# A change to a kernel

A Trainium2 kernel in raw Bass. Each change is traced through the code before it is run; then its result is given, and at the end why.

## The inputs

From the reference program:

~~~python
kernel_name = 'mk_lm_tower_d1_tok_ids2048_r4_551424'
~~~

The reference program's inputs, by name, type and shape:

~~~text
x: int32 [4, 512]
L0_tok_W: float32 [32000, 512]
L0_tok_delta_values: float32 [32768]
L0_tok_token_indices: int32 [64]
L0_attn_norm_w: float32 [512]
L0_attn_in_proj_w: float32 [6448, 512]
L0_attn_conv_w: float32 [3072, 4]
L0_attn_conv_b: float32 [3072]
L0_attn_dt_bias: float32 [48]
L0_attn_A_log: float32 [48]
L0_attn_D_param: float32 [48]
L0_attn_inner_norm_w: float32 [3072]
L0_attn_out_proj_w: float32 [512, 3072]
L0_attn_conv_state: float32 [1, 3072, 3]
L0_attn_ssm_state: float32 [1, 48, 128, 64]
L0_ffn_w1: float32 [2048, 512]
L0_ffn_g1: float32 [512]
L0_ffn_w2: float32 [2048, 512]
L0_ffn_g2: float32 [512]
L0_ffn_w3: float32 [512, 2048]
L0_ffn_g3: float32 [2048]
~~~

## The kernel

This version passes the check below. Parts that the changes do not touch are left out, as marked.

~~~python
from contextlib import ExitStack
import numpy as np
import concourse.bass as bass
from concourse import mybir
F32 = mybir.dt.float32
F32R = mybir.dt.float32r
BF16 = mybir.dt.bfloat16
I32 = mybir.dt.int32
ALU = mybir.AluOpType
ACT = mybir.ActivationFunctionType
AX = mybir.AxisListType
P = 128
VOCAB, DIM, TRAINED = 32000, 512, 64
BATCH, SEQ = 4, 512
TOKENS = BATCH * SEQ
TILES = TOKENS // P
KT = DIM // P
HEADS, HEAD, STATE, TAPS = 48, 64, 128, 4
INNER = HEADS * HEAD
GH = 4
GC = GH * HEAD
GROUPS = HEADS // GH
GT = GC // P
CHUNKS = SEQ // P
SLOTS = BATCH * CHUNKS
# ... lines 26 to 31 left out
def newton_rsqrt(eng, sem, count, y, v, t, steps=3):
# ... lines 33 to 44 left out
def embed(nc, d, k):
    with ExitStack() as ctx:
        def sb(name, shape, dt=F32):
            return ctx.enter_context(nc.sbuf_tensor(name, shape, dt))
        def sem(name):
            return ctx.enter_context(nc.semaphore(name))
        id_row = k["b_tok"][0:TRAINED, :, :].rearrange("p t c -> p (t c)").bitcast(I32)
        row_f = k["c_t"][0:TRAINED, :]
        row_wrap = k["cb"][0:TRAINED, :, :].rearrange("p t c -> p (t c)")
# ... lines 54 to 58 left out
        tok = sb("tok", [TRAINED, 1], I32)
        tok_f = sb("tok_f", [TRAINED, 1])
        tok_wrap = sb("tok_wrap", [TRAINED, 1])
        delta = sb("delta", [TRAINED, DIM])
        delta_rest = sb("delta_rest", [TRAINED, DIM])
        delta_parts = sb("delta_parts", [TRAINED, 3, DIM], BF16)
        norm_row = sb("norm_row", [P, DIM])
        stats = sb("stats", [P, TILES, 6])
        mv = sb("mv", [P, TILES, 2])
        names = ("var", "rstd", "ms", "rrms", "tmp_c", "shift")
        var, rstd, ms, rrms, tmp, shift = (sb(n, [P, TILES]) for n in names)
        x1 = sb("x1", [P, 4, DIM])
        resid = sb("resid", [P, 2, DIM])
# ... lines 72 to 78 stand in the diff
        bcd_loaded, bcd_hi_done, stats_ready = sem("em_bcd"), sem("em_bcdhi"), sem("em_stats")
        added, x1_ready, resid_ready, xs_ready = sem("em_added"), sem("em_x1"), sem("em_resid"), sem("em_xs")
        resid_stored = [sem(f"em_stored{i}") for i in range(2)]
        xt_done, hi_done, lo_done = sem("em_xt"), sem("em_hi"), sem("em_lo")
        w_loaded = [sem(f"em_w{i}") for i in range(2)]
        w_summed = sem("em_wsum")
        h0 = k["acc"]
        n_w = 3 * HIDDEN * DIM // P // WCOLS
        QT = TILES // 4
        block = ctx.enter_context(nc.Block())
        @block.sync
        def _(sp):
            sp.dma_start(id_col[:, :], d["id_col"]).then_inc(loaded, 16)
            sp.dma_start(tok[:, :], d["tok"]).then_inc(loaded, 16)
            sp.dma_start(id_row, d["id_row"].partition_broadcast(TRAINED)).then_inc(loaded, 16)
            sp.dma_start(delta[:, :], d["delta"]).then_inc(loaded, 16)
            sp.dma_start(norm_row[:, :], d["norm_w"].partition_broadcast(P)).then_inc(loaded, 16)
            sp.dma_start(k["ident"][:, :], d["ident"]).then_inc(loaded, 16)
# ... lines 97 to 124 left out
        def _(act):
            act.wait_ge(bcd_loaded, 16)
            act.activation(k["bcd_hi"][:, :, :], k["bcd_raw"][:, :, :], ACT.Identity).then_inc(bcd_hi_done, 1)
            def sizes(n):
                act.wait_ge(w_loaded[n % 2], 16 * (n // 2 + 1))
                act.activation(w_raw[:, n % 2, :], w_raw[:, n % 2, :], ACT.Abs,
                               accum_out=k["w_sum"][:, n:n + 1]).then_inc(w_summed, 1)
            def normalised(t):
                if t >= 4:
                    act.wait_ge(xs_ready, t - 3)
                    act.wait_ge(resid_ready, t - 3)
                act.activation(x1[:, t % 4, :], h0[:, t, :], ACT.Identity, scale=rstd[:, t:t + 1],
                               bias=shift[:, t:t + 1]).then_inc(x1_ready, 1)
# ... lines 138 to 151 stand in the diff
        def _(pe):
            pe.wait_ge(hit_ready, 1)
            for t in range(TILES):
                if t >= 4:
                    pe.wait_ge(added, t - 3)
                for i in range(3):
                    last = pe.matmul(p_delta[t % 4][:, :], hit[:, t * P:(t + 1) * P], delta_parts[:, i, :],
                                     start=(i == 0), stop=(i == 2))
# ... lines 160 to 169 stand in the diff
        def _(dve):
            n = 0
            def link(ins):
                nonlocal n
                n += 1
                ins.then_inc(chain, 1)
                dve.wait_ge(chain, n)
            def wrapped(f, wrap, ints):
                link(dve.tensor_copy(f, ints))
                link(dve.tensor_scalar(wrap, f, 0.0, float(VOCAB), ALU.is_lt, ALU.mult))
                link(dve.tensor_tensor(f, f, wrap, ALU.add))
            dve.wait_ge(loaded, 6 * 16)
            wrapped(col_f[:, :], col_wrap[:, :], id_col[:, :])
# ... lines 183 to 201 left out
                    dve.bn_stats(stats[:, t - 1, :], h0[:, t - 1, :]).then_inc(chain, 1)
                    n += 1
            dve.wait_ge(added, TILES)
            link(dve.bn_stats(stats[:, TILES - 1, :], h0[:, TILES - 1, :]))
            for t in range(TILES):
                dve.bn_aggr(mv[:, t, :], stats[:, t, :]).then_inc(chain, 1)
            n += TILES
            dve.wait_ge(chain, n)
            link(dve.tensor_scalar(var[:, :], mv[:, :, 1], EPS_NORM, None, ALU.add))
            n = newton_rsqrt(dve, chain, n, rstd[:, :], var[:, :], tmp[:, :])
            link(dve.tensor_tensor(ms[:, :], rstd[:, :], rstd[:, :], ALU.mult))
            link(dve.tensor_tensor(ms[:, :], ms[:, :], mv[:, :, 1], ALU.mult))
            link(dve.tensor_scalar(ms[:, :], ms[:, :], EPS_RMS, None, ALU.add))
# ... lines 215 to 231 stand in the diff
        def sb(name, shape, dt=F32):
            return ctx.enter_context(nc.sbuf_tensor(name, shape, dt))
        def sem(name):
            return ctx.enter_context(nc.semaphore(name))
        TC = TILES * HEADS
        w_hi, w_lo = k["bcd_hi"], k["bcd_lo"]
        b_t = sb("b_t", [P, TOKENS])
        dt_pre = sb("dt_pre", [HEADS, TOKENS])
        soft = sb("soft", [HEADS, TOKENS])
        cum = sb("cum", [HEADS, TOKENS])
        cum_hi = sb("cum_hi", [HEADS, TOKENS], F32R)
        cum_lo = sb("cum_lo", [HEADS, TOKENS], F32R)
        cum_tok = sb("cum_tok", [P, TC])
        tri = sb("tri", [P, P])
        pick_last = sb("pick_last", [P, P])
# ... lines 247 to 253 stand in the diff
        cols_f = soft[0:10, 2 * GH * P:2 * GH * P + 2 * P].rearrange("r (n c) -> r n c", n=2)
        p_proj = [ctx.enter_context(nc.psum_tensor(f"p_bcd{i}", [P, SEQ], F32)) for i in range(2)]
        p_cb = ctx.enter_context(nc.psum_tensor("p_cb", [P, 4, P], F32))
        p_bt = ctx.enter_context(nc.psum_tensor("p_bt", [P, 4, P], F32))
        p_ct = [ctx.enter_context(nc.psum_tensor(f"p_ct{i}", [P, 512], F32)) for i in range(2)]
        p_cq = [ctx.enter_context(nc.psum_tensor(f"p_cq{i}", [P, 512], F32)) for i in range(2)]
        HC = TC // 2
        loaded, biases = sem("bd_loaded"), sem("bd_biases")
        proj_done, evicted_a, evicted_v = sem("bd_proj"), sem("bd_eva"), sem("bd_evv")
        steps_a, steps_v, consts = sem("bd_sa"), sem("bd_sv"), sem("bd_consts")
        cb_done, cb_masked, bt_done, bt_copied = sem("bd_cb"), sem("bd_cbm"), sem("bd_bt"), sem("bd_btc")
        cum_ready, hi_ready, lo_ready, stored = sem("bd_cum"), sem("bd_hi"), sem("bd_lo"), sem("bd_stored")
        ct_done, tok_ready, cq_done, diff_ready = sem("bd_ct"), sem("bd_tok"), sem("bd_cq"), sem("bd_diff")
        keep_in, zeroed = sem("bd_keep"), sem("bd_zero")
        sizes, mean_done, ln_in, ln_done = sem("bd_sizes"), sem("bd_mean"), sem("bd_lnin"), sem("bd_ln")
        block = ctx.enter_context(nc.Block())
        @block.sync
        def _(sp):
# ... lines 272 to 278 stand in the diff
                sp.dma_start(to, of).then_inc(loaded, 16)
            sp.wait_ge(steps_v, 1)
            sp.dma_start(dt_pre[:, :], d["keep"].partition_broadcast(HEADS)).then_inc(keep_in, 16)
            sp.wait_ge(hi_ready, 1)
            sp.dma_start(d["cum"][0], cum_hi[:, :].bitcast(F32)).then_inc(stored, 16)
            sp.wait_ge(lo_ready, 1)
            sp.dma_start(d["cum"][1], cum_lo[:, :].bitcast(F32)).then_inc(stored, 16)
            sp.wait_ge(stored, 32)
        @block.gpsimd
        def _(pool):
            pool.memset(k["acc"][:, :, :], 0.0).then_inc(zeroed, 1)
        @block.tensor
        def _(pe):
            def project(n, b, j):
# ... lines 293 to 295 left out
                for w, x in ((w_hi, k["x_hi"]), (w_hi, k["x_lo"]), (w_lo, k["x_hi"])):
                    for c in range(KT):
                        last = pe.matmul(p_proj[n % 2][:, :], w[:, c, j * P:(j + 1) * P],
                                         x[:, c, b * SEQ:(b + 1) * SEQ], start=(i == 0), stop=(i == 3 * KT - 1))
                        i += 1
                last.then_inc(proj_done, 1)
# ... lines 302 to 308 left out
            for b in range(BATCH):
                for j in range(2):
                    project(BATCH + 2 * b + j, b, j)
                if b == 1:
                    pe.wait_ge(cum_ready, 1)
                    for t in range(TILES):
                        h, c = t // (TILES // 2), t % (TILES // 2)
                        last = pe.transpose(p_ct[h][:, c * HEADS:(c + 1) * HEADS], cum[:, t * P:(t + 1) * P],
                                            k["ident"][0:HEADS, 0:HEADS])
                    last.then_inc(ct_done, 1)
# ... lines 319 to 323 left out
                for q in range(CHUNKS):
                    at = slice((b * CHUNKS + q) * P, (b * CHUNKS + q + 1) * P)
                    last = pe.matmul(p_cb[:, q, :], b_t[:, at], k["c_t"][:, at], start=True, stop=True)
                last.then_inc(cb_done, 1)
                for q in range(CHUNKS):
                    at = slice((b * CHUNKS + q) * P, (b * CHUNKS + q + 1) * P)
                    last = pe.transpose(p_bt[:, q, :], b_t[:, at], k["ident"][:, :])
                last.then_inc(bt_done, 1)
            pe.wait_ge(tok_ready, 2)
            pe.wait_ge(ln_in, 1)
            for h in range(2):
                last = pe.matmul(p_cq[h][:, 0:HC], pick_last[:, :], cum_tok[:, h * HC:(h + 1) * HC],
                                 start=True, stop=True)
            last.then_inc(cq_done, 1)
        @block.scalar
        def _(act):
            act.wait_ge(biases, 2 * 16)
            act.activation(neg_a[:, :], a_log[:, :], ACT.Exp).then_inc(steps_a, 1)
            for b in range(BATCH):
                at = slice(b * SEQ, (b + 1) * SEQ)
                act.wait_ge(proj_done, b + 1)
# ... lines 345 to 351 stand in the diff
            act.wait_ge(steps_a, 3)
            act.activation(soft[:, :], soft[:, :], ACT.Ln, bias=1.0).then_inc(steps_a, 1)
            act.wait_ge(ln_in, 1)
            act.activation(k["ath"][:, :], den[:, :], ACT.Ln).then_inc(ln_done, 1)
            for b in range(BATCH):
                act.wait_ge(proj_done, BATCH + 2 * b + 1)
                act.activation(b_t[:, b * SEQ:(b + 1) * SEQ], p_proj[0][:, :], ACT.Identity).then_inc(evicted_a, 1)
                if b == 1:
                    act.wait_ge(cum_ready, 1)
                    act.activation(cum_hi[:, :], cum[:, :], ACT.Identity).then_inc(hi_ready, 1)
                act.wait_ge(bt_done, b + 1)
                act.activation(k["b_tok"][:, b * CHUNKS:(b + 1) * CHUNKS, :], p_bt[:, :, :], ACT.Identity
                               ).then_inc(bt_copied, 1)
                if b == 1:
                    act.wait_ge(tok_ready, 2)
                    act.activation(k["e_cum"][:, :], cum_tok[:, :], ACT.Exp)
            act.wait_ge(cq_done, 1)
            for h in range(2):
                act.activation(k["e_all"][:, h * HC:(h + 1) * HC], p_cq[h][:, 0:HC], ACT.Exp).then_inc(steps_a, 1)
            act.wait_ge(diff_ready, 2)
# ... lines 372 to 380 stand in the diff
                              ).then_inc(sizes, 1)
            dve.wait_ge(mean_done, 1)
            dve.tensor_scalar(s3[:, :], p_cq[0][:, 0:3], 1.0 / (HIDDEN * DIM), None, ALU.mult).then_inc(sizes, 1)
            dve.wait_ge(sizes, 2)
            dve.tensor_scalar(k["inv3"][:, :], s3[:, :], EPS_BIT, None, ALU.add).then_inc(sizes, 1)
            dve.tensor_scalar(den[:, :], s3[:, :], -1.0, 1.0, ALU.mult, ALU.add).then_inc(sizes, 1)
            dve.wait_ge(sizes, 4)
            dve.reciprocal(k["inv3"][:, :], k["inv3"][:, :])
            dve.reciprocal(den[:, :], den[:, :]).then_inc(sizes, 1)
            dve.wait_ge(sizes, 5)
            dve.scalar_tensor_tensor(out=den[:, :], in0=s3[:, :], scalar=1.0, in1=den[:, :],
                                     op0=ALU.add, op1=ALU.mult).then_inc(ln_in, 1)
            dve.wait_ge(ln_done, 1)
# ... lines 394 to 400 left out
            def mask_cb(b):
                dve.wait_ge(cb_done, b + 1)
                dve.tensor_tensor(k["cb"][:, b * CHUNKS:(b + 1) * CHUNKS, :], p_cb[:, :, :],
                                  tri[:, :].unsqueeze(1).to_broadcast([P, CHUNKS, P]), ALU.mult
# ... lines 405 to 429 left out
def mixer(nc, d, k):
    with ExitStack() as ctx:
        def sb(name, shape, dt=F32):
            return ctx.enter_context(nc.sbuf_tensor(name, shape, dt))
        def sem(name):
            return ctx.enter_context(nc.semaphore("mx_" + name))
        stage = sb("stage", [P, 2, DIM])
        wi_hi = sb("wi_hi", [P, 2 * GT, KT, P], F32R)
        wi_lo = sb("wi_lo", [P, 2 * GT, KT, P], F32R)
# ... lines 439 to 441 left out
        d_now = sb("d_now", [P, GH])
        all_now = sb("all_now", [P, TILES, GH])
# ... lines 444 to 448 left out
        m_t = sb("m_t", [P, 2, GH, P])
        x_dec = sb("x_dec", [P, GH, HEAD])
        xd = sb("xd", [P, GH, HEAD])
        y = sb("y", [P, 2, GC])
        h_first = sb("h_first", [P, GH, HEAD])
        h_next = sb("h_next", [P, GH, HEAD])
        h_dec = sb("h_dec", [P, GH, HEAD])
# ... lines 456 to 459 left out
        def bank(name, shape):
            return ctx.enter_context(nc.psum_tensor(name, shape, F32))
        p_proj = [bank(f"p_proj{i}", [P, SEQ]) for i in range(2)]
        p_d = bank("p_d", [P, GH, P])
        p_y = bank("p_y", [P, 2, GH, HEAD])
        p_s = bank("p_s", [P, 512])
        p_yt = bank("p_yt", [P, 512])
        p_xt = bank("p_xt", [P, CHUNKS, P])
        p_o = bank("p_o", [P, DIM])
        raw_in = [sem(f"raw_in{i}") for i in range(2)]
        rows_in = [sem(f"rows_in{i}") for i in range(2)]
        h_in = sem("h_in")
        w_hi_done, w_lo_done = sem("w_hi"), sem("w_lo")
        par_done = sem("par")
        tables_done = sem("tables")
        proj_done = sem("proj")
        raw_done, tap_done = sem("raw"), sem("tap")
        conv_done = sem("conv")
        xth_done, zth_done = sem("xth"), sem("zth")
        x_done, z_done = sem("x"), sem("z")
        xt_done, xtok_done = sem("xt"), sem("xtok")
        d_done, e_done, m_done = sem("d"), sem("e"), sem("m")
        y_mm, ys_done, xd_done, yx_done, y_done = sem("y_mm"), sem("ys"), sem("xd"), sem("yx"), sem("y")
        xdec_done, s_done, hdec_done, h_done = sem("xdec"), sem("s"), sem("hdec"), sem("h")
        yt_done, gate_done, ghi_done, glo_done = sem("yt"), sem("gate"), sem("ghi"), sem("glo")
        sq_done, o_done, acc_done = sem("sq"), sem("o"), sem("acc")
        def wait(eng, s, per_group, g, local, unit=1):
            v = count(per_group, g, local)
            if isinstance(v, int) and v <= 0:
                return
            eng.wait_ge(s, v * unit)
        def exists(g, slot):
            return not isinstance(g, int) or 0 <= g * SLOTS + slot < GROUPS * SLOTS
        def groups(eng, body):
            for s in range(-4, SLOTS):
                body(0, s)
            with eng.Fori(1, GROUPS - 1) as g:
                for s in range(SLOTS):
                    body(g, s)
            for s in range(SLOTS + 2):
# ... lines 500 to 506 left out
        block = ctx.enter_context(nc.Block())
        @block.sync
        def _(sp):
# ... lines 510 to 512 left out
            def load_rows(g, s):
                wait(sp, d_done, 16, g, s - 1)
                at = slice((s % SLOTS) * P, (s % SLOTS + 1) * P)
                gg = g + s // SLOTS
                heads = bass.ds(gg * GH, GH)
                sp.dma_start(k["rows"][0:2, s % 2, :].bitcast(F32).rearrange("r (h t) -> r h t", h=GH),
                             d["cum"][:, heads, at]).then_inc(rows_in[s % 2], 16)
                for part in range(2):
                    sp.dma_start(k["cols"][2 + part * GH:2 + (part + 1) * GH, s % 2, :].bitcast(F32),
                                 d["cum"][part, heads, at]).then_inc(rows_in[s % 2], 16)
            def body(g, s):
# ... lines 524 to 534 left out
                if s in (4, 5, 8, 9) and exists(g, SLOTS):
                    j = (4, 5, 8, 9).index(s)
                    load_weights(g, j + 2, d["w_in"][g + 1, j])
                if s == 14 and exists(g, SLOTS):
# ... lines 539 to 543 left out
        def _(pe):
            def split_products(out, w_hi, w_lo, x_hi, x_lo, order=(0, 1, 2)):
                n = len(w_hi)
                for p, k_th in enumerate(order):
                    w, x = ((w_hi, x_hi), (w_hi, x_lo), (w_lo, x_hi))[k_th]
                    for c in range(n):
                        last = pe.matmul(out, w[c], x[c], start=(p == 0 and c == 0),
                                         stop=(p == 2 and c == n - 1))
                return last
            def body(g, s):
                if exists(g, s + 4):
                    i, j, is_x = kind(s)
                    b = i % BATCH
                    if i % BATCH == 0:
                        wait(pe, w_lo_done, 6, g, (6 if i else 0) + j + 1)
                    if is_x:
                        wait(pe, z_done, 8, g, x_count(i - 1, j))
                    else:
                        wait(pe, raw_done, 8, g, x_count(i, j - GT))
                        wait(pe, tap_done, 8, g, x_count(i, j - GT))
                    at = slice(b * SEQ, (b + 1) * SEQ)
                    split_products(p_proj[j % 2][:, :],
                                   [wi_hi[:, j, c, :] for c in range(KT)], [wi_lo[:, j, c, :] for c in range(KT)],
                                   [k["x_hi"][:, c, at] for c in range(KT)], [k["x_lo"][:, c, at] for c in range(KT)]
                                   ).then_inc(proj_done, 1)
                if exists(g, s + 1):
                    wait(pe, e_done, 16, g, s + 1)
# ... lines 571 to 580 stand in the diff
                    if s == 2:
                        wait(pe, w_lo_done, 6, g, 6)
                    o = s % 2
                    split_products(p_o[:, :], [g_hi[:, o, c, :] for c in range(GT)],
                                   [g_lo[:, o, c, :] for c in range(GT)],
                                   [wo_hi[:, c, :] for c in range(GT)], [wo_lo[:, c, :] for c in range(GT)]
                                   ).then_inc(o_done, 1)
                i, q = s // CHUNKS, s % CHUNKS
                if exists(g, s):
                    wait(pe, y_done, 16, g, s)
                    if q == 0:
                        state = h_first
                        if i == 0:
# ... lines 594 to 598 left out
                    at = slice((s % SLOTS) * P, (s % SLOTS + 1) * P)
                    pe.matmul(p_y[:, 1, :, :], k["c_t"][:, at], state[:, :, :], start=True, stop=True)
                    wait(pe, m_done, 16, g, s + 1)
                    for h in range(GH):
                        last = pe.matmul(p_y[:, 0, h, :], m_t[:, s % 2, h, :],
                                         x_tok[:, i % 2, q, h * HEAD:(h + 1) * HEAD], start=True, stop=True)
                    last.then_inc(y_mm, 1)
                if q >= 2 and exists(g, s + 4):
# ... lines 607 to 609 left out
                    for c in range(CHUNKS):
                        last = pe.transpose(p_xt[:, c, :], conv[:, j, c * P:(c + 1) * P], k["ident"][:, :])
                    last.then_inc(xt_done, 1)
                if q < CHUNKS - 1 and exists(g, s):
                    wait(pe, xdec_done, 12, g, state_count(i, q))
                    wait(pe, h_done, 12, g, state_count(i, q) - 1)
                    pe.matmul(p_s[:, 0:GC], k["b_tok"][:, s % SLOTS, :],
                              x_dec[:, :, :].rearrange("p h c -> p (h c)"), start=True, stop=True
                              ).then_inc(s_done, 1)
                if exists(g, s - 1):
                    wait(pe, y_done, 16, g, s)
                    wait(pe, gate_done, 16, g, s - 1)
                    for c in range(GT):
                        last = pe.transpose(p_yt[:, c * P:(c + 1) * P], y[:, (s - 1) % 2, c * P:(c + 1) * P],
                                            k["ident"][:, :])
                    last.then_inc(yt_done, 1)
            groups(pe, body)
        @block.scalar
        def _(act):
            def weight_hi(g, n):
                wait(act, raw_in[n % 2], 3, g, (4 + n) // 2 + 1, 16)
                if n < 2:
                    wait(act, o_done, 16, g, 0)
                    wait(act, par_done, 2, g, 2)
                    act.activation(wo_hi[:, n, :], stage[:, n % 2, :], ACT.Identity,
                                   scale=half[:, 6 * n + 5:6 * n + 6]).then_inc(w_hi_done, 1)
                else:
                    wait(act, proj_done, 16, g, 12 + n - 2 + 1)
                    act.activation(wi_hi[:, n - 2, :, :].rearrange("p c m -> p (c m)"), stage[:, n % 2, :],
                                   ACT.Identity).then_inc(w_hi_done, 1)
            def body(g, s):
# ... lines 641 to 643 left out
                if exists(g, s - 2):
                    wait(act, gate_done, 16, g, s - 1)
                    wait(act, o_done, 16, g, s - 3)
                    act.activation(g_hi[:, s % 2, :, :], gate[:, :, :], ACT.Identity).then_inc(ghi_done, 1)
                if exists(g, s - 1):
# ... lines 649 to 651 left out
                    at = ((s - 1) % SLOTS) * GROUPS + gg
# ... lines 653 to 655 left out
                if exists(g, s + 4):
                    wait(act, proj_done, 16, g, 4 * i + j + 1)
                    if is_x:
                        wait(act, conv_done, 24, g, 3 * x_count(i - 1, j))
                        act.activation(pad[:, j, TAPS - 1:], p_proj[j % 2][:, :], ACT.Identity).then_inc(raw_done, 1)
                        wait(act, par_done, 2, g, 2 * (i // BATCH) + 2)
                        wait(act, xt_done, 8, g, x_count(i - 1, j))
                        act.activation(conv[:, j, :], p_proj[j % 2][:, :], ACT.Identity,
                                       bias=half[:, 6 * j + 4:6 * j + 5], scale=half[:, 6 * j + 3:6 * j + 4]
                                       ).then_inc(tap_done, 1)
                    else:
                        wait(act, gate_done, 16, g, 4 * (i - 1))
                        act.activation(z2[:, i % 2, j - GT, :], p_proj[j % 2][:, :], ACT.Tanh, scale=0.5
                                       ).then_inc(zth_done, 1)
                if exists(g, s + 1):
                    wait(act, d_done, 16, g, s + 2)
                    wait(act, y_mm, 16, g, s)
                    act.activation(m_t[:, (s + 1) % 2, :, :], p_d[:, :, :], ACT.Exp).then_inc(e_done, 1)
                if j in (1, 2) and exists(g, s + 3):
                    wait(act, conv_done, 24, g, 3 * x_count(i, j - 1))
                    wait(act, x_done, 8, g, x_count(i, j - 1) - 1)
                    act.activation(th_x[:, :], conv[:, j - 1, :], ACT.Tanh).then_inc(xth_done, 1)
                if s == 1:
                    for n in range(2):
                        weight_hi(g, n)
                i, q = s // CHUNKS, s % CHUNKS
                if q >= 2 and exists(g, s + 4):
                    j = q - 2
                    wait(act, xt_done, 8, g, x_count(i + 1, j))
                    wait(act, y_mm, 16, g, 4 * i)
                    wait(act, xd_done, 16, g, 4 * i)
                    wait(act, xdec_done, 12, g, 3 * i)
                    act.activation(x_tok[:, (i + 1) % 2, :, j * P:(j + 1) * P], p_xt[:, :, :], ACT.Identity
                                   ).then_inc(xtok_done, 1)
                if 8 <= s < 12 and exists(g, SLOTS):
# ... lines 691 to 693 left out
        def _(dve):
# ... lines 695 to 709 left out
            def tables(g):
                dve.tensor_copy(d_now[:, :], k["d_row"][:, bass.ds(g * GH, GH)]).then_inc(tables_done, 1)
                dve.tensor_copy(all_now[:, :, :], k["e_all"][:, :].rearrange("p (t h) -> p t h", h=HEADS)
                                [:, :, bass.ds(g * GH, GH)]).then_inc(tables_done, 1)
            def per_head(e, t, g):
                return e[:, bass.ds(g * GH + t * HEADS, GH)].unsqueeze(2).to_broadcast([P, GH, HEAD])
            def body(g, s):
# ... lines 717 to 732 left out
                if q < CHUNKS - 1 and exists(g, s):
                    wait(dve, xtok_done, 8, g, x_count(i, GT - 1))
                    wait(dve, s_done, 12, g, state_count(i, q) - 1)
                    dve.tensor_tensor(x_dec[:, :, :],
                                      x_tok[:, i % 2, q, :].rearrange("p (h c) -> p h c", h=GH),
                                      per_head(k["e_rest"], s % SLOTS, g), ALU.mult).then_inc(xdec_done, 1)
# ... lines 739 to 748 left out
                if s > -4 and exists(g, s + 3):
                    if is_x:
                        n = x_count(i, j)
                        wait(dve, raw_done, 8, g, n)
                        wait(dve, par_done, 2, g, 2 * (i // BATCH) + 2)
                        wait(dve, tap_done, 8, g, n)
                        for tap in range(TAPS - 1):
                            wait(dve, conv_done, 24, g, 3 * (n - 1) + tap)
                            dve.scalar_tensor_tensor(out=conv[:, j, :], in0=pad[:, j, tap:tap + SEQ],
                                                     scalar=half[:, 6 * j + tap:6 * j + tap + 1], in1=conv[:, j, :],
                                                     op0=ALU.mult, op1=ALU.add).then_inc(conv_done, 1)
                    else:
                        n = x_count(i, j - GT)
                        wait(dve, zth_done, 8, g, n)
                        dve.scalar_tensor_tensor(out=z2[:, i % 2, j - GT, :], in0=z2[:, i % 2, j - GT, :], scalar=1.0,
                                                 in1=p_proj[j % 2][:, :], op0=ALU.add, op1=ALU.mult
# ... lines 765 to 773 stand in the diff
                    t = s % SLOTS
                    wait(dve, y_mm, 16, g, s + 1)
                    wait(dve, yt_done, 16, g, s - 1)
                    wait(dve, sq_done, 16, g, s - 1)
                    dve.tensor_tensor(yv, p_y[:, 1, :, :], per_head(k["e_cum"], t, g), ALU.mult
                                      ).then_inc(ys_done, 1)
                    if q < CHUNKS - 1:
                        wait(dve, s_done, 12, g, state_count(i, q))
                        wait(dve, hdec_done, 12, g, state_count(i, q))
                        dve.tensor_tensor(h_next[:, :, :], h_dec[:, :, :],
                                          p_s[:, 0:GC].rearrange("p (h c) -> p h c", h=GH), ALU.add
                                          ).then_inc(h_done, 1)
                if exists(g, s - 2):
                    wait(dve, o_done, 16, g, s - 1)
                    t = (s - 2) % SLOTS
# ... lines 789 to 793 left out
                if 8 <= s < 12 and exists(g, SLOTS):
                    weight_lo(g, s - 6)
                if s == 15 and exists(g, SLOTS):
                    tables(g + 1)
                if s == 10 and exists(g, SLOTS):
# ... lines 799 to 803 left out
        def _(pool):
            def per_head(e):
                return e.unsqueeze(2).to_broadcast([P, GH, HEAD])
            def body(g, s):
                if not exists(g, s) or s < 0:
                    return
                i, q, t = s // CHUNKS, s % CHUNKS, s % SLOTS
# ... lines 811 to 814 left out
                pool.tensor_tensor(xd[:, :, :], x_tok[:, i % 2, q, :].rearrange("p (h c) -> p h c", h=GH),
# ... lines 816 to 828 left out
                yv = y[:, s % 2, :].rearrange("p (h c) -> p h c", h=GH)
                pool.tensor_tensor(yv, yv, xd[:, :, :], ALU.add).then_inc(yx_done, 1)
            groups(pool, body)
def ffn(nc, d, k):
    with ExitStack() as ctx:
        def sb(name, shape, dt=F32):
            return ctx.enter_context(nc.sbuf_tensor(name, shape, dt))
        def sem(name):
            return ctx.enter_context(nc.semaphore("ff_" + name))
# ... lines 838 to 842 left out
        tern = sb("tern", [P, 3, KT * HIDDEN], BF16)
# ... lines 844 to 856 left out
        q_t = sb("q_t", [P, 2, 2 * KT, P], BF16)
# ... lines 858 to 867 left out
        def bank(name, shape, dt=F32):
            return ctx.enter_context(nc.psum_tensor(name, shape, dt))
        p1 = [bank(f"p_w1_{i}", [P, DIM]) for i in range(2)]
        p2 = [bank(f"p_w2_{i}", [P, DIM]) for i in range(2)]
        p_q = bank("p_q", [P, 2 * KT, P], BF16)
        p_h = [bank(f"p_h{i}", [P, HH, P], BF16) for i in range(2)]
        p_o = bank("p_out", [P, DIM])
        loaded, first = sem("loaded"), sem("first")
# ... lines 876 to 887 left out
        def wait(eng, s, per_tile, t, local=0, unit=1):
            g, k_th = t
            value = (2 * per_tile * unit) * g + (per_tile * k_th + local) * unit
            if isinstance(value, int) and value <= 0:
                return
            eng.wait_ge(s, value)
# ... lines 894 to 907 left out
        block = ctx.enter_context(nc.Block())
        @block.sync
        def _(sp):
# ... lines 911 to 914 left out
            for n in range(2):
                sp.dma_start(g12[:, n, :], d["g12"][n].partition_broadcast(P)).then_inc(loaded, 16)
            sp.dma_start(g3[:, :], d["g3"].partition_broadcast(P)).then_inc(loaded, 16)
# ... lines 918 to 937 left out
        def _(pe):
            def turn_inputs(t):
                wait(pe, q12_done, 2, t, 2)
                wait(pe, qtc_done, 1, t)
                for w in range(2):
                    for c in range(KT):
                        last = pe.transpose(p_q[:, w * KT + c, :], q12[:, w, c * P:(c + 1) * P], k["ident_b"][:, :])
                last.then_inc(qt_done, 1)
            def turn_hidden(t, half):
                wait(pe, q3_done, 1, t, 1)
                wait(pe, htc_done, 2, t, half - 1)
                for c in range(HH):
                    at = (half * HH + c) * P
                    last = pe.transpose(p_h[half][:, c, :], q3[:, at:at + P], k["ident_b"][:, :])
                last.then_inc(ht_done, 1)
            def up(t, n):
                wait(pe, qtc_done, 1, t, 1)
                wait(pe, h_done, NQ, t, n - 1)
                for w, p in ((0, p1), (1, p2)):
                    for c in range(KT):
                        at = c * HIDDEN + n * DIM
                        last = pe.matmul(p[n % 2][:, :], q_t[:, t[1] % 2, w * KT + c, :], tern[:, w, at:at + DIM],
                                         start=(c == 0), stop=(c == KT - 1))
                last.then_inc(w12_done, 1)
            def down(t):
                wait(pe, res_done, 1, t)
                for c in range(HT):
                    if c % HH == 0:
                        wait(pe, htc_done, 2, t, 1 + c // HH)
                    last = pe.matmul(p_o[:, :], q3_t[:, c, :], tern[:, 2, c * DIM:(c + 1) * DIM],
                                     start=(c == 0), stop=(c == HT - 1))
                last.then_inc(o_done, 1)
# ... lines 970 to 986 left out
        def _(act):
            def squashed(i):
                act.wait_ge(raw_in[i % 2], 16 * (i // 2 + 1))
                act.activation(raw[:, i % 2, :], raw[:, i % 2, :], ACT.Tanh,
                               scale=k["inv3"][:, i // per_w:i // per_w + 1]).then_inc(tanh_done, 1)
# ... lines 992 to 1010 left out
            def body(t):
                back = tile(t, -2)
                for n in range(NQ):
                    if exists(t):
# ... lines 1015 to 1017 left out
                        act.activation(sw[:, n % 2, :], p1[n % 2][:, :], ACT.Silu,
                                       scale=deq12[:, t[1] % 2, 0:1]).then_inc(sw_done, 1)
# ... lines 1020 to 1040 left out
        def _(pool):
            pool.wait_ge(loaded, 3 * 16)
# ... lines 1043 to 1053 left out
        def _(dve):
# ... lines 1055 to 1093 left out
            dve.wait_ge(loaded, 3 * 16)
# ... lines 1095 to 1221 left out
def build(nc, d):
    d = dict(d)
    d["resid"] = nc.dram_tensor("resid_scratch", [TILES, P, DIM], F32, kind="Internal").ap()
    d["cum"] = nc.dram_tensor("cum_scratch", [2, HEADS, TOKENS], F32, kind="Internal").ap()
    with ExitStack() as ctx:
        def sb(name, shape, dt=F32):
            return ctx.enter_context(nc.sbuf_tensor(name, shape, dt))
        TC = TILES * HEADS
        k = {
# ... lines 1231 to 1236 left out
            "ident_b": sb("ident_b", [P, P], BF16),
        }
        with ExitStack() as inner:
            def sbi(name, shape, dt=F32):
                return inner.enter_context(nc.sbuf_tensor(name, shape, dt))
            k.update({
                "x_hi": sbi("x_hi", [P, KT, TOKENS], F32R),
                "x_lo": sbi("x_lo", [P, KT, TOKENS], F32R),
                "b_tok": sbi("b_tok", [P, TILES, P]),
                "c_t": sbi("c_t", [P, TOKENS]),
                "cb": sbi("cb", [P, TILES, P]),
                "e_cum": sbi("e_cum", [P, TC]),
                "e_all": sbi("e_all", [P, TC]),
# ... lines 1250 to 1256 stand in the diff
            with ExitStack() as early:
                for name, dt in (("bcd_raw", F32), ("bcd_hi", F32R), ("bcd_lo", F32R)):
                    k[name] = early.enter_context(nc.sbuf_tensor(name, [P, KT, 3 * P], dt))
                embed(nc, d, k)
                decays(nc, d, k)
            mixer(nc, d, k)
        ffn(nc, d, k)
def layouts(x, L0_tok_W, L0_tok_delta_values, L0_tok_token_indices, L0_attn_norm_w, L0_attn_in_proj_w,
            L0_attn_conv_w, L0_attn_conv_b, L0_attn_dt_bias, L0_attn_A_log, L0_attn_D_param,
            L0_attn_inner_norm_w, L0_attn_out_proj_w, L0_attn_conv_state, L0_attn_ssm_state,
            L0_ffn_w1, L0_ffn_g1, L0_ffn_w2, L0_ffn_g2, L0_ffn_w3, L0_ffn_g3):
    c = np.ascontiguousarray
    w = np.asarray(L0_attn_in_proj_w)
    turned = c(w.T).reshape(KT, P, w.shape[0]).transpose(1, 0, 2)
    z, xc = turned[:, :, :INNER], turned[:, :, INNER:2 * INNER]
    w_in = np.stack([xc.reshape(P, KT, GROUPS, GT, P), z.reshape(P, KT, GROUPS, GT, P)], 3)
    w_in = w_in.transpose(2, 3, 4, 0, 1, 5).reshape(GROUPS, 2 * GT, P, KT * P)
    at = 2 * INNER
    w_bcd = np.concatenate([turned[:, :, at:at + 2 * STATE], turned[:, :, at + 2 * STATE:],
                            turned[:, :, :P - HEADS]], 2)
    per_channel = np.concatenate([np.asarray(L0_attn_conv_w), np.asarray(L0_attn_conv_b)[:, None],
                                  np.asarray(L0_attn_inner_norm_w)[:, None]], 1)
    params = np.concatenate([per_channel.reshape(GROUPS, GT, P, 6).transpose(2, 0, 1, 3).reshape(P, GROUPS, 12),
                             np.asarray(L0_attn_conv_state)[0].reshape(GROUPS, GT, P, 3).transpose(2, 0, 1, 3)
                             .reshape(P, GROUPS, 6)], 2)
    kmajor = lambda a, n: c(np.asarray(a).T).reshape(n, P, -1).transpose(1, 0, 2).reshape(P, -1, WCOLS).transpose(1, 0, 2)
    first = np.asarray(L0_attn_ssm_state)[0].reshape(GROUPS, GH, STATE, HEAD).transpose(0, 2, 1, 3)
    i = np.arange(P)
    rows = np.zeros((10, 2, GH, P), np.float32)
    cols = np.zeros((10, 2, P), np.float32)
    cols[0:2] = 1.0
    for part in range(2):
        for h in range(GH):
            rows[2 + part * GH + h, :, h, :] = -1.0
    return {
        "id_col": c(np.asarray(x).reshape(TILES, P).T),
        "id_row": c(np.asarray(x).reshape(TOKENS)),
        "tok": c(np.asarray(L0_tok_token_indices).reshape(TRAINED, 1)),
        "delta": c(np.asarray(L0_tok_delta_values).reshape(DIM, TRAINED).T),
        "W": c(np.asarray(L0_tok_W)),
        "norm_w": c(np.asarray(L0_attn_norm_w)),
        "w_in": c(w_in), "w_bcd": c(w_bcd), "params": c(params),
        "w_out": c(np.asarray(L0_attn_out_proj_w).T).reshape(GROUPS, GT, P, DIM),
        "dt_bias": c(np.asarray(L0_attn_dt_bias).reshape(HEADS, 1)),
        "a_log": c(np.asarray(L0_attn_A_log).reshape(HEADS, 1)),
        "D": c(np.asarray(L0_attn_D_param)),
        "h_first": c(first),
        "w_ffn": c(np.concatenate([kmajor(L0_ffn_w1, KT), kmajor(L0_ffn_w2, KT), kmajor(L0_ffn_w3, HT)], 0)),
        "g12": c(np.stack([np.asarray(L0_ffn_g1), np.asarray(L0_ffn_g2)])),
        "g3": c(np.asarray(L0_ffn_g3)),
# ... lines 1307 to 1313 stand in the diff
    }
def kernel(**inputs):
    import concourse.bacc as bacc
    from concourse.bass_utils import run_bass_kernel_spmd
    nc = bacc.Bacc("TRN2", target_bir_lowering=False, num_devices=1)
    arrays, d = {}, {}
    for name, a in layouts(**inputs).items():
        a = np.ascontiguousarray(a)
        arrays[f"in_{name}"] = a
        d[name] = nc.dram_tensor(f"in_{name}", a.shape, mybir.dt.from_np(a.dtype), kind="ExternalInput").ap()
    d["out"] = nc.dram_tensor("out_dram", [TOKENS, DIM], F32, kind="ExternalOutput").ap()
    build(nc, d)
    result = run_bass_kernel_spmd(nc, [arrays], core_ids=[0])
    return result.results[0]["out_dram"].reshape(BATCH, SEQ, DIM)
~~~

## The check

Each version is built for the chip and then run in the instruction-level simulator with its race detector on. The run must end, and the outputs must be finite and agree with the reference within bounds. A version can fail by a data race, a semaphore race, a deadlock, NaN or inf, wrong values, a read of memory that it has not written, or a refusal by the build. The simulator fills memory that was never written with NaN and refuses most reads of bytes that still belong to an earlier tile.

## Change 1, to the kernel above

~~~diff
--- before.py
+++ after.py
@@ -72,7 +72,7 @@
         xs = sb("xs", [P, 2, DIM])
         w_raw = sb("w_raw", [P, 2, WCOLS])
         p_delta = [ctx.enter_context(nc.psum_tensor(f"p_delta{i}", [P, DIM], F32)) for i in range(4)]
-        p_xt = [ctx.enter_context(nc.psum_tensor(f"p_xt{i}", [P, KT, P], F32)) for i in range(2)]
+        p_xt = [ctx.enter_context(nc.psum_tensor(f"p_xt{i}", [P, KT, P], F32)) for i in range(4)]
         loaded, ids_ready, chain = sem("em_loaded"), sem("em_ids"), sem("em_chain")
         hit_ready, delta_done = sem("em_hit"), sem("em_delta")
         gathered = [sem(f"em_gathered{i}") for i in range(4)]
@@ -138,14 +138,14 @@
             for n in range(n_w - 4):
                 sizes(n)
             act.wait_ge(stats_ready, 1)
-            normalised(0)
-            normalised(1)
+            for t in range(3):
+                normalised(t)
             for t in range(TILES):
                 act.wait_ge(xt_done, t + 1)
-                act.activation(k["x_hi"][:, :, t * P:(t + 1) * P], p_xt[t % 2][:, :, :], ACT.Identity
+                act.activation(k["x_hi"][:, :, t * P:(t + 1) * P], p_xt[t % 4][:, :, :], ACT.Identity
                                ).then_inc(hi_done, 1)
-                if t + 2 < TILES:
-                    normalised(t + 2)
+                if t + 3 < TILES:
+                    normalised(t + 3)
                 if t % 4 == 1:
                     sizes(n_w - 4 + t // 4)
         @block.tensor
@@ -160,10 +160,10 @@
                 last.then_inc(delta_done, 1)
             for t in range(TILES):
                 pe.wait_ge(xs_ready, t + 1)
-                if t >= 2:
-                    pe.wait_ge(lo_done, t - 1)
+                if t >= 4:
+                    pe.wait_ge(lo_done, t - 3)
                 for j in range(KT):
-                    last = pe.transpose(p_xt[t % 2][:, j, :], xs[:, t % 2, j * P:(j + 1) * P],
+                    last = pe.transpose(p_xt[t % 4][:, j, :], xs[:, t % 2, j * P:(j + 1) * P],
                                         k["ident"][:, :])
                 last.then_inc(xt_done, 1)
         @block.vector
@@ -215,17 +215,17 @@
             dve.scalar_tensor_tensor(out=shift[:, :], in0=mv[:, :, 0], scalar=-1.0, in1=rstd[:, :],
                                      op0=ALU.mult, op1=ALU.mult).then_inc(stats_ready, 1)
             n = newton_rsqrt(dve, chain, n, rrms[:, :], ms[:, :], tmp[:, :])
-            for t in range(TILES + 1):
+            for t in range(TILES + 2):
                 if t < TILES:
                     dve.wait_ge(x1_ready, t + 1)
                     if t >= 2:
                         dve.wait_ge(xt_done, t - 1)
                     dve.scalar_tensor_tensor(out=xs[:, t % 2, :], in0=x1[:, t % 4, :], scalar=rrms[:, t:t + 1],
                                              in1=norm_row[:, :], op0=ALU.mult, op1=ALU.mult).then_inc(xs_ready, 1)
-                if t >= 1:
-                    u = t - 1
+                if t >= 2:
+                    u = t - 2
                     dve.wait_ge(hi_done, u + 1)
-                    dve.tensor_tensor(k["x_lo"][:, :, u * P:(u + 1) * P], p_xt[u % 2][:, :, :],
+                    dve.tensor_tensor(k["x_lo"][:, :, u * P:(u + 1) * P], p_xt[u % 4][:, :, :],
                                       k["x_hi"][:, :, u * P:(u + 1) * P], ALU.subtract).then_inc(lo_done, 1)
 def decays(nc, d, k):
     with ExitStack() as ctx:
@@ -247,7 +247,6 @@
         dt_bias = sb("dt_bias", [HEADS, 1])
         a_log = sb("a_log", [HEADS, 1])
         neg_a = sb("neg_a", [HEADS, 1])
-        neg_mask_f = sb("neg_mask_f", [P, P])
         ones = k["c_t"][:, 0:P]
         sum3, s3, den = (sb(n, [P, 3]) for n in ("sum3", "s3", "den"))
         rows_f = soft[0:10, 0:2 * GH * P].rearrange("r (n c) -> r n c", n=2)
@@ -272,7 +271,7 @@
             for to, of in ((dt_bias[:, :], d["dt_bias"]), (a_log[:, :], d["a_log"])):
                 sp.dma_start(to, of).then_inc(biases, 16)
             for to, of in ((ones, d["ones"]), (tri[:, :], d["tri"]),
-                           (pick_last[:, :], d["pick_last"]), (neg_mask_f[:, :], d["neg_mask"]),
+                           (pick_last[:, :], d["pick_last"]),
                            (rows_f, d["rows"]), (cols_f, d["cols"]),
                            (k["d_row"][:, :], d["D"].partition_broadcast(P)),
                            (k["params"][:, :, :], d["params"])):
@@ -345,7 +344,7 @@
                 act.activation(dt_pre[:, at], p_proj[b % 2][0:HEADS, :], ACT.Identity,
                                bias=dt_bias[:, 0:1]).then_inc(evicted_a, 1)
             act.wait_ge(evicted_a, BATCH)
-            act.wait_ge(consts, 4)
+            act.wait_ge(consts, 3)
             act.activation(soft[:, :], dt_pre[:, :], ACT.Abs).then_inc(steps_a, 1)
             act.wait_ge(steps_a, 2)
             act.activation(soft[:, :], soft[:, :], ACT.Exp, scale=-1.0).then_inc(steps_a, 1)
@@ -372,9 +371,8 @@
             act.activation(k["e_rest"][:, :], k["e_rest"][:, :], ACT.Exp)
         @block.vector
         def _(dve):
-            dve.wait_ge(loaded, 8 * 16)
+            dve.wait_ge(loaded, 7 * 16)
             dve.tensor_copy(k["ident_b"][:, :], k["ident"][:, :]).then_inc(consts, 1)
-            dve.tensor_copy(k["neg_mask"][:, :], neg_mask_f[:, :]).then_inc(consts, 1)
             dve.tensor_copy(k["rows"][:, :, :], rows_f).then_inc(consts, 1)
             dve.tensor_copy(k["cols"][:, :, :], cols_f).then_inc(consts, 1)
             dve.tensor_reduce(sum3[:, :], k["w_sum"][:, :].rearrange("p (w c) -> p w c", w=3), AX.X, ALU.add
@@ -571,10 +569,7 @@
                     wait(pe, rows_in[(s + 1) % 2], 24, g, 3 * ((s + 1) // 2 + 1), 16)
                     pe.matmul(p_d[:, :, :], k["cols"][:, (s + 1) % 2, :],
                               k["rows"][:, (s + 1) % 2, :].rearrange("r (h t) -> r h t", h=GH),
-                              start=True, stop=False)
-                    pe.matmul(p_d[:, :, :], k["ident_b"][:, :],
-                              k["neg_mask"][:, :].unsqueeze(1).to_broadcast([P, GH, P]),
-                              start=False, stop=True).then_inc(d_done, 1)
+                              start=True, stop=True).then_inc(d_done, 1)
                 if exists(g, s - 2):
                     wait(pe, glo_done, 16, g, s - 1)
                     wait(pe, acc_done, 16, g, s - 2)
@@ -765,9 +760,9 @@
                                                  ).then_inc(z_done, 1)
                 if exists(g, s + 1):
                     wait(dve, e_done, 16, g, s + 2)
-                    dve.tensor_tensor(m_t[:, (s + 1) % 2, :, :], m_t[:, (s + 1) % 2, :, :],
-                                      k["cb"][:, (s + 1) % SLOTS, :].unsqueeze(1).to_broadcast([P, GH, P]), ALU.mult
-                                      ).then_inc(m_done, 1)
+                    dve.scalar_tensor_tensor(out=m_t[:, (s + 1) % 2, :, :], in0=m_t[:, (s + 1) % 2, :, :], scalar=1.0,
+                                             in1=k["cb"][:, (s + 1) % SLOTS, :].unsqueeze(1).to_broadcast([P, GH, P]),
+                                             op0=ALU.min, op1=ALU.mult).then_inc(m_done, 1)
                 i, q = s // CHUNKS, s % CHUNKS
                 yv = y[:, s % 2, :].rearrange("p (h c) -> p h c", h=GH)
                 if exists(g, s):
@@ -1250,7 +1245,6 @@
                 "e_rest": sbi("e_rest", [P, TC]),
                 "d_row": sbi("d_row", [P, HEADS]),
                 "params": sbi("params", [P, GROUPS, 18]),
-                "neg_mask": sbi("neg_mask", [P, P], BF16),
                 "rows": sbi("rows", [10, 2, GH * P], F32R),
                 "cols": sbi("cols", [10, 2, P], F32R),
             })
@@ -1307,7 +1301,6 @@
         "ident": np.eye(P, dtype=np.float32),
         "ones": np.ones((P, P), np.float32),
         "tri": (i[:, None] <= i[None, :]).astype(np.float32),
-        "neg_mask": np.where(i[:, None] <= i[None, :], 0.0, -1e38).astype(np.float32),
         "pick_last": np.broadcast_to((i == P - 1)[:, None], (P, P)).astype(np.float32),
         "keep": (np.arange(TOKENS) % P != 0).astype(np.float32),
         "rows": rows.reshape(10, 2, GH * P), "cols": cols,
~~~

### Trace

1. The hunks, in order.
 - `p_xt` in `embed` grows from 2 to 4 tiles of `[P, KT, P]` F32.
 - The scalar queue runs `normalised` three tiles ahead instead of two, and reads `p_xt[t % 4]`.
 - The tensor queue waits `lo_done, t - 3` from `t >= 4` and writes `p_xt[t % 4]`.
 - The vector loop runs `TILES + 2` trips, with `u = t - 2` and `p_xt[u % 4]`.
 - `neg_mask_f` and its DMA go. The waits become `consts, 3` and `loaded, 7 * 16`, and the copy into `k["neg_mask"]` goes.
 - In `mixer` the second matmul into `p_d` goes; the first becomes `start=True, stop=True` and carries `d_done`.
 - The mask multiply on `m_t` becomes a `scalar_tensor_tensor` with `ALU.min` 1.0, then `ALU.mult`.
 - The `neg_mask` tile in `build` and the `neg_mask` array in `layouts` go.

2. PSUM space in `embed`. One `p_xt` tile is 4 × 128 × 4 = 2048 bytes per partition, one bank. One `p_delta` tile is 512 × 4 = 2048 bytes, one bank. Four and four make 8 banks, 16384 bytes, exactly what the Trainium skill's PSUM page gives per partition. No other PSUM tile is printed in `embed`, and `decays` allocates from its own `ExitStack`. It fits with nothing over.

3. Scalar queue, first trips. `normalised(0)`, `(1)`, `(2)` need no slot wait, since only `t >= 4` waits; they fill `x1` slots 0, 1, 2. At trip 0, after `xt_done` 1, hi(0) is written and `normalised(3)` fills slot 3. At trip 1 `normalised(4)` rewrites slot 0 behind `xs_ready >= 1` and `resid_ready >= 1`, so both readers of tile 0 are finished. At trip 7, `normalised(10)` rewrites slot 2 behind counts of 7, which covers tile 6, the former holder of slot 2. Trip 12 issues `normalised(15)`, and later trips issue none. `x1` is therefore protected by the wait inside `normalised`, whatever the lead.

4. Vector loop by hand. Trip 0 waits `x1_ready` 1 and writes xs slot 0. Trip 1 writes xs slot 1. Trip 2 waits `xt_done` 1, so transpose 0 has read slot 0, rewrites it, then waits `hi_done` 1 and does lo(0) from bank 0. Trip 9 waits `xt_done` 8 (transpose 7 read slot 1), writes xs(9), then does lo(7) from bank 3. Trips 16 and 17 do only lo(14) and lo(15). Every u from 0 to 15 is covered once.

5. Tensor queue. Transposes 0 to 3 write four different banks, needing only `xs_ready`. Transpose 4 writes bank 0 behind `lo_done >= 1`; lo(0) itself followed `hi_done >= 1`, so both readers of bank 0 are ordered before the write. Transpose 15 waits `lo_done` 12, which is lo(11), the last user of bank 3. Could two engines meet in one bank? hi(t) follows `xt_done`, lo(t) follows `hi_done`, and the next write follows `lo_done`; accesses to a bank are in a chain.

6. Is there a cycle? Vector trip t needs `normalised(t)`, issued at scalar trip t−3 after hi(t−3), which needs transpose t−3. That needs xs(t−3) and lo(t−7), which the vector queue issued at trips t−3 and t−5. Then lo(t−2) needs hi(t−2), scalar trip t−2, whose transpose needs xs(t−2) and lo(t−6); both are older. The scalar queue's `normalised(t+3)` needs only xs(t−1) and the residual of tile t−1. The residual's producer is left out; the printed vector loop does not make it. No printed wait points forward, so the pipeline advances.

7. Constants in `decays`. The remaining list is ones, tri, pick_last, rows_f, cols_f, d_row, params: seven DMAs of 16, matching `7 * 16`. The full total is awaited, so partial increments from several DMAs cannot stand in for one. `consts` now gets increments for ident_b, rows, cols: three, matching `act.wait_ge(consts, 3)`. That wait guards `soft`, in which `rows_f` and `cols_f` lie, before `ACT.Abs` overwrites it; reaching 3 requires both copies complete. Lines 302 to 308 and 394 to 400 are left out, so a further wait on either semaphore there cannot be seen.

8. Names. Printed uses of `neg_mask` are the DMA, the copy, the removed matmul, the tile and the array; all are removed together. `ident_b` keeps its writer and its use in `ffn`.

9. The single `p_d` matmul. With `start=True` it overwrites all `[P, GH, P]` = 512 columns, and with `stop=True` no accumulation is left open. `d_done` is still incremented once per slot, now by the matmul that reads `rows` and `cols`; `load_rows` waits `d_done` before reloading and stays sound. The scalar exp waits `d_done` s+2, count unchanged.

10. Values. `p_d[s, h, t]` is cum[t] − cum[s]: ones against the two cum rows, −1 rows against the cum columns. For s ≤ t cum falls within the chunk, so the exponent is at most about 0 and the exp at most about 1; `min` with 1.0 changes nothing beyond rounding. For s > t the exponent is now positive, where −1e38 used to force 0. `mask_cb` multiplies `p_cb` by `tri`, and `tri` is `i[:, None] <= i[None, :]`, zero exactly at s > t in the same [s, t] layout. So min(exp, 1) × 0 = 0, as before.

11. Can the exp overflow? 127 steps of softplus(dt) times |A| may pass 88, and then `m_t` holds inf between the exp and the vector operation. Without the min, inf × 0 would be NaN. With `op0=ALU.min` first, inf becomes 1.0 and the product is 0. NaN cannot come from the exp, since its input is a finite difference of finite sums. The inf is confined to `m_t`: the only reader before the matmul is this instruction, since the tensor queue waits `m_done`. What remains is whether the simulator objects to a transient inf in SBUF; the stated check asks that outputs be finite, and the sizes of `a_log` and dt are not printed.

12. The new instruction's operands. Its tensors are F32 in SBUF starting at partition 0, so the Vector page's quadrant hazard does not arise. The scalar is an immediate. `in1` is a `[P, GH, P]` broadcast with step 0, two free dimensions, the same shape as the replaced `tensor_tensor`. `out` over `in0` is the same address pattern, and this op has two SBUF inputs, so no two-port split reorders it.

13. Weighing. Banks, semaphore counts and loop ends all agree, and the removed names go together. The riskiest new access is the multiply over the unmasked s > t part of `m_t`; `op0=ALU.min, op1=ALU.mult` with the `tri`-masked `cb` closes it. The leading residual risk is a finite check that trips on an overflowed exp, then an unseen wait on `loaded` or `consts`. The forecast is a pass.

Verdict before the run: it passes the check (chance of passing: 75 in 100).

### Result

The version produced NaN or inf.

~~~text
NonfiniteError: dt.float32@p_d_set:[[512, 128], [1, 512]]_acted has 2610 nonfinite elements, 3.9825439453125%
~~~

## Trying a fix

Step 11 found this overflow: `p_d`'s 128 × 512 values, acted on by `ACT.Exp`, hold 2610 nonfinite of 65536, or 3.98%. The later `ALU.min` comes too late; the exponent must be clamped before the exp.

~~~diff
--- before.py
+++ after.py
@@ -478,4 +478,5 @@
         xt_done, xtok_done = sem("xt"), sem("xtok")
         d_done, e_done, m_done = sem("d"), sem("e"), sem("m")
+        neg_done = sem("neg")
         y_mm, ys_done, xd_done, yx_done, y_done = sem("y_mm"), sem("ys"), sem("xd"), sem("yx"), sem("y")
         xdec_done, s_done, hdec_done, h_done = sem("xdec"), sem("s"), sem("hdec"), sem("h")
@@ -666,5 +667,9 @@
                     wait(act, d_done, 16, g, s + 2)
                     wait(act, y_mm, 16, g, s)
-                    act.activation(m_t[:, (s + 1) % 2, :, :], p_d[:, :, :], ACT.Exp).then_inc(e_done, 1)
+                    act.activation(m_t[:, (s + 1) % 2, :, :], p_d[:, :, :], ACT.Relu, scale=-1.0
+                                   ).then_inc(neg_done, 1)
+                    wait(act, neg_done, 16, g, s + 2)
+                    act.activation(m_t[:, (s + 1) % 2, :, :], m_t[:, (s + 1) % 2, :, :], ACT.Exp, scale=-1.0
+                                   ).then_inc(e_done, 1)
                 if j in (1, 2) and exists(g, s + 3):
                     wait(act, conv_done, 24, g, 3 * x_count(i, j - 1))
~~~

Relu of the negated difference is never negative, so the exp with scale -1.0 stays within 0 and 1. `tri` still zeroes s > t. `neg_done` rises once per slot, like `d_done`, and only the scalar queue waits for it, so no new cycle arises. Both activations follow the `y_mm` wait, and `e_done` still follows the last read of `p_d`. The risk is a second fault elsewhere or a limit on semaphores. Chance of passing: 90 in 100.

The patched version passed the check.

The run confirms that clamping before the exp ends the nonfinite result and that `neg_done` brings no deadlock or race; the patched version was not run on a chip. It cures the fault. It adds a second activation per slot and leaves `ALU.min` redundant. The matmul into `p_d` still waits for `e_done`, though the Relu is now the last reader. "must be clamped" is too strong: the removed mask also kept the exp finite.

## Why change 1 failed

The rule comes from the message: in this simulator an activation result must itself be finite, whatever a later instruction does. In the earlier kernel the −1e38 mask made the exp at s > t equal 0. Without it the exponent there is positive, and where it is large enough the exp overflows.

On a chip, an inf would become min(inf, 1) × 0 = 0, so by the code's arithmetic only the checker objects. This was not run, and nothing printed here shows how VectorE's min treats inf.

The trace in hindsight. Step 11 reached the very place and then dropped it: "The inf is confined to `m_t`" and "the stated check asks that outputs be finite". It left open whether the simulator objects to a transient inf, and leaned on the reading that finiteness is judged on outputs alone. The check also lists "NaN or inf" as a failure without limiting it to outputs.

The sizes of `a_log` and dt are not printed, but step 11 itself admitted that the sum "may pass 88".

Step 10's algebra holds for the final product. It notes that the exponent at s > t is now positive but does not ask whether its exp is finite. In step 13, "closes it" holds for the multiply only, since the `ALU.min` runs after the exp has written its result. Step 13 named this as the leading risk yet ranked it below a pass. The counts in steps 2 to 9 hold in the runs: the patched version keeps the eight banks, the lead of three, the seven DMAs and the three `consts` increments, and it passed.

To carry over. When a change removes what bounds the input of an exp, such as a mask, check whether the exp can now overflow, even if a clamp follows it. This simulator rejects the nonfinite activation result itself, even where the next instruction would remove it.
